# Expert blocks: per-tile expert weight selection moved from the Vector engine to the Scalar engine, with the waits around it rearranged

A Trainium2 kernel in raw Bass, reviewed for correctness before it was run.

## The reference

~~~python
import numpy as np
import jax
import jax.numpy as jnp
def _softmax(x, axis=-1):
    return jax.nn.softmax(x, axis=axis)
def _gelu(x):
    return jax.nn.gelu(x, approximate=True)
def _silu(x):
    return jax.nn.silu(x)
def _sigmoid(x):
    return jax.nn.sigmoid(x)
def _layernorm(x, axis=-1, eps=1e-05):
    m = jnp.mean(x, axis=axis, keepdims=True)
    v = jnp.var(x, axis=axis, keepdims=True)
    return (x - m) / jnp.sqrt(v + eps)
def _scatter_add(tgt, idx, src, axis=0):
    return tgt.at[idx].add(src)
def _segment_sum(src, seg, n):
    return jax.ops.segment_sum(src, seg, n)
kernel_name = 'mk_seq_postln_d2_jaxref_r8_4a9e5d'
def setup_inputs(seed: int=0):
    np.random.seed(seed)
    _w = jnp.asarray
    def _L0_attn_setup():
        import jax, jax.numpy as jnp
        import numpy as np
        import math
        HIDDEN = 128
        key = jax.random.key(seed)
        kx, kq, kk, kv = jax.random.split(key, 4)
        B, S, H = (4, 512, HIDDEN)
        scale = 1.0 / math.sqrt(H)
        x = jax.random.normal(kx, (B, S, H), dtype=jnp.float32)
        Wq = jax.random.normal(kq, (H, H), dtype=jnp.float32) * scale
        Wk = jax.random.normal(kk, (H, H), dtype=jnp.float32) * scale
        Wv = jax.random.normal(kv, (H, H), dtype=jnp.float32) * scale
        return {'x': x, 'Wq': Wq, 'Wk': Wk, 'Wv': Wv}
    _L0_attn_in = _L0_attn_setup()
    def _L0_ffn_setup():
        import jax, jax.numpy as jnp
        import numpy as np
        MIN_EXPERT_CAPACITY = 4
        CAPACITY_FACTOR = 1.0
        def _moe_forward(x, router_w, w1, b1, w2, b2):
            B, S, D = x.shape
            E = router_w.shape[1]
            G = 1
            T = B * S
            C = max(int(round(CAPACITY_FACTOR * T / E)), MIN_EXPERT_CAPACITY)
            xt = x.reshape(G, T, D)
            logits = jnp.einsum('gtd,de->gte', xt, router_w)
            probs = jax.nn.softmax(logits, axis=-1)
            gate = jnp.max(probs, axis=-1)
            idx = jnp.argmax(probs, axis=-1)
            emask = jax.nn.one_hot(idx, E, dtype=x.dtype)
            pos = jnp.cumsum(emask, axis=1) * emask - 1.0
            pos = pos.astype(jnp.int32)
            slot = jax.nn.one_hot(pos, C, dtype=x.dtype)
            dispatch = emask[..., None] * slot
            combine = dispatch * gate[..., None, None]
            expert_inputs = jnp.einsum('gtd,gtec->gecd', xt, dispatch)
            h = jax.nn.relu(jnp.einsum('gecd,edf->gecf', expert_inputs, w1) + b1[None, :, None, :])
            expert_outputs = jnp.einsum('gecf,efd->gecd', h, w2) + b2[None, :, None, :]
            out = jnp.einsum('gecd,gtec->gtd', expert_outputs, combine)
            return out.reshape(B, S, D)
        key = jax.random.key(seed)
        k0, k1, k2, k3 = jax.random.split(key, 4)
        B, S, D, E, F = (4, 256, 128, 8, 512)
        x = jax.random.normal(k0, (B, S, D), dtype=jnp.float32)
        router_w = jax.random.normal(k1, (D, E), dtype=jnp.float32) * D ** (-0.5)
        w1 = jax.random.normal(k2, (E, D, F), dtype=jnp.float32) * D ** (-0.5)
        b1 = jnp.zeros((E, F), dtype=jnp.float32)
        w2 = jax.random.normal(k3, (E, F, D), dtype=jnp.float32) * F ** (-0.5)
        b2 = jnp.zeros((E, D), dtype=jnp.float32)
        return {'x': x, 'router_w': router_w, 'w1': w1, 'b1': b1, 'w2': w2, 'b2': b2}
    _L0_ffn_in = _L0_ffn_setup()
    def _L1_attn_setup():
        import jax, jax.numpy as jnp
        import numpy as np
        B, L, D = (2, 256, 128)
        H, HD = (16, 64)
        LD = 32
        key = jax.random.key(seed)
        ks = jax.random.split(key, 6)
        s = lambda fan_in: 1.0 / np.sqrt(fan_in)
        x_bld = jax.random.normal(ks[0], (B, L, D), dtype=jnp.float32)
        Wq = jax.random.normal(ks[1], (D, H, HD), dtype=jnp.float32) * s(D)
        Wkv_down = jax.random.normal(ks[2], (D, LD), dtype=jnp.float32) * s(D)
        Wk_up = jax.random.normal(ks[3], (LD, H, HD), dtype=jnp.float32) * s(LD)
        Wv_up = jax.random.normal(ks[4], (LD, H, HD), dtype=jnp.float32) * s(LD)
        Wout = jax.random.normal(ks[5], (H, HD, D), dtype=jnp.float32) * s(H * HD)
        return {'x_bld': x_bld, 'Wq': Wq, 'Wkv_down': Wkv_down, 'Wk_up': Wk_up, 'Wv_up': Wv_up, 'Wout': Wout}
    _L1_attn_in = _L1_attn_setup()
    def _L1_ffn_setup():
        import jax, jax.numpy as jnp
        import numpy as np
        B, S, D, H, E = (4, 256, 128, 512, 8)
        key = jax.random.key(seed)
        ks = jax.random.split(key, 8)
        s_d = 1.0 / np.sqrt(D)
        s_h = 1.0 / np.sqrt(H)
        return {'x': jax.random.normal(ks[0], (B, S, D), dtype=jnp.float32), 'gate_w': jax.random.uniform(ks[1], (E, D), jnp.float32, -s_d, s_d), 'gate_b': jax.random.uniform(ks[2], (E,), jnp.float32, -s_d, s_d), 'w1': jax.random.uniform(ks[3], (E, H, D), jnp.float32, -s_d, s_d), 'b1': jax.random.uniform(ks[4], (E, H), jnp.float32, -s_d, s_d), 'w2': jax.random.uniform(ks[5], (E, D, H), jnp.float32, -s_h, s_h), 'b2': jax.random.uniform(ks[6], (E, D), jnp.float32, -s_h, s_h)}
    _L1_ffn_in = _L1_ffn_setup()
    _d = {'L0_attn_x': _L0_attn_in['x'], 'L0_attn_Wq': _L0_attn_in['Wq'], 'L0_attn_Wk': _L0_attn_in['Wk'], 'L0_attn_Wv': _L0_attn_in['Wv'], 'L0_ffn_router_w': _L0_ffn_in['router_w'], 'L0_ffn_w1': _L0_ffn_in['w1'], 'L0_ffn_b1': _L0_ffn_in['b1'], 'L0_ffn_w2': _L0_ffn_in['w2'], 'L0_ffn_b2': _L0_ffn_in['b2'], 'L1_attn_Wq': _L1_attn_in['Wq'], 'L1_attn_Wkv_down': _L1_attn_in['Wkv_down'], 'L1_attn_Wk_up': _L1_attn_in['Wk_up'], 'L1_attn_Wv_up': _L1_attn_in['Wv_up'], 'L1_attn_Wout': _L1_attn_in['Wout'], 'L1_ffn_gate_w': _L1_ffn_in['gate_w'], 'L1_ffn_gate_b': _L1_ffn_in['gate_b'], 'L1_ffn_w1': _L1_ffn_in['w1'], 'L1_ffn_b1': _L1_ffn_in['b1'], 'L1_ffn_w2': _L1_ffn_in['w2'], 'L1_ffn_b2': _L1_ffn_in['b2']}
    _x0 = _d['L0_attn_x']
    _d['L0_attn_x'] = jax.random.normal(jax.random.fold_in(jax.random.key(seed), 1), (2, 1024, 128), dtype=_x0.dtype)
    del _x0
    return _d
def reference(L0_attn_x, L0_attn_Wq, L0_attn_Wk, L0_attn_Wv, L0_ffn_router_w, L0_ffn_w1, L0_ffn_b1, L0_ffn_w2, L0_ffn_b2, L1_attn_Wq, L1_attn_Wkv_down, L1_attn_Wk_up, L1_attn_Wv_up, L1_attn_Wout, L1_ffn_gate_w, L1_ffn_gate_b, L1_ffn_w1, L1_ffn_b1, L1_ffn_w2, L1_ffn_b2):
    def _L0_attn_ref(x, Wq, Wk, Wv):
        import jax, jax.numpy as jnp
        import numpy as np
        import math
        HIDDEN = 128
        B, S, H = x.shape
        q = jnp.einsum('bsh,oh->bso', x, Wq)
        k = jnp.einsum('bsh,oh->bso', x, Wk)
        v = jnp.einsum('bsh,oh->bso', x, Wv)
        scores = jnp.einsum('bqh,bkh->bqk', q, k) / jnp.sqrt(jnp.float32(H))
        causal = jnp.tril(jnp.ones((S, S), dtype=bool))
        scores = jnp.where(causal[None, :, :], scores, -jnp.inf)
        att = jax.nn.softmax(scores, axis=-1)
        return jnp.einsum('bqk,bkh->bqh', att, v)
    def _L0_ffn_ref(x, router_w, w1, b1, w2, b2):
        import jax, jax.numpy as jnp
        import numpy as np
        MIN_EXPERT_CAPACITY = 4
        CAPACITY_FACTOR = 1.0
        def _moe_forward(x, router_w, w1, b1, w2, b2):
            B, S, D = x.shape
            E = router_w.shape[1]
            G = 1
            T = B * S
            C = max(int(round(CAPACITY_FACTOR * T / E)), MIN_EXPERT_CAPACITY)
            xt = x.reshape(G, T, D)
            logits = jnp.einsum('gtd,de->gte', xt, router_w)
            probs = jax.nn.softmax(logits, axis=-1)
            gate = jnp.max(probs, axis=-1)
            idx = jnp.argmax(probs, axis=-1)
            emask = jax.nn.one_hot(idx, E, dtype=x.dtype)
            pos = jnp.cumsum(emask, axis=1) * emask - 1.0
            pos = pos.astype(jnp.int32)
            slot = jax.nn.one_hot(pos, C, dtype=x.dtype)
            dispatch = emask[..., None] * slot
            combine = dispatch * gate[..., None, None]
            expert_inputs = jnp.einsum('gtd,gtec->gecd', xt, dispatch)
            h = jax.nn.relu(jnp.einsum('gecd,edf->gecf', expert_inputs, w1) + b1[None, :, None, :])
            expert_outputs = jnp.einsum('gecf,efd->gecd', h, w2) + b2[None, :, None, :]
            out = jnp.einsum('gecd,gtec->gtd', expert_outputs, combine)
            return out.reshape(B, S, D)
        return _moe_forward(x, router_w, w1, b1, w2, b2)
    def _L1_attn_ref(x_bld, Wq, Wkv_down, Wk_up, Wv_up, Wout):
        import jax, jax.numpy as jnp
        import numpy as np
        B, L, D = (2, 256, 128)
        H, HD = (16, 64)
        LD = 32
        q_blhd = jnp.einsum('bld,dhk->blhk', x_bld, Wq)
        latent_bll = jnp.einsum('bld,dc->blc', x_bld, Wkv_down)
        k_blhd = jnp.einsum('blc,chk->blhk', latent_bll, Wk_up)
        v_blhd = jnp.einsum('blc,chk->blhk', latent_bll, Wv_up)
        attn = jnp.einsum('bqhd,bkhd->bhqk', q_blhd, k_blhd) / jnp.sqrt(jnp.asarray(HD, dtype=x_bld.dtype))
        l = x_bld.shape[1]
        mask = (jnp.arange(l)[None, :] <= jnp.arange(l)[:, None])[None, None]
        neg_inf = jnp.finfo(attn.dtype).min
        attn = jax.nn.softmax(jnp.where(mask, attn, neg_inf), axis=-1)
        y_blhd = jnp.einsum('bhqk,bkhd->bqhd', attn, v_blhd)
        return jnp.einsum('bqhd,hdo->bqo', y_blhd, Wout)
    def _L1_ffn_ref(x, gate_w, gate_b, w1, b1, w2, b2):
        import jax, jax.numpy as jnp
        import numpy as np
        B, S, D, H, E = (4, 256, 128, 512, 8)
        b, s, d = x.shape
        xf = x.reshape(-1, d)
        logits = xf @ gate_w.T + gate_b
        top1 = jnp.argmax(logits, axis=-1)
        out = jnp.zeros_like(xf)
        n_experts = w1.shape[0]
        for e in range(n_experts):
            h = jax.nn.relu(xf @ w1[e].T + b1[e])
            y = h @ w2[e].T + b2[e]
            out = out + jnp.where((top1 == e)[:, None], y, jnp.zeros((), y.dtype))
        return out.reshape(b, s, d)
    x = L0_attn_x
    x = _layernorm(x + _L0_attn_ref(x, L0_attn_Wq, L0_attn_Wk, L0_attn_Wv), axis=-1)
    x = _layernorm(x + _L0_ffn_ref(x, L0_ffn_router_w, L0_ffn_w1, L0_ffn_b1, L0_ffn_w2, L0_ffn_b2), axis=-1)
    x = _layernorm(x + _L1_attn_ref(x, L1_attn_Wq, L1_attn_Wkv_down, L1_attn_Wk_up, L1_attn_Wv_up, L1_attn_Wout), axis=-1)
    x = _layernorm(x + _L1_ffn_ref(x, L1_ffn_gate_w, L1_ffn_gate_b, L1_ffn_w1, L1_ffn_b1, L1_ffn_w2, L1_ffn_b2), axis=-1)
    return x
_drawn_inputs = setup_inputs
def setup_inputs(seed=0):
    import zlib
    import numpy as np
    out = dict(_drawn_inputs(seed))
    spreads = {'L0_ffn_b1': (0.0, 0.1), 'L0_ffn_b2': (0.0, 0.1)}
    factors = {'L1_ffn_b1': 2.847}
    for name, (base, spread) in spreads.items():
        noise = np.random.default_rng([zlib.crc32(name.encode()), seed]).standard_normal(out[name].shape)
        drawn = base * np.exp(spread * noise) if base else spread * noise
        out[name] = jnp.asarray(drawn.astype(out[name].dtype))
    for name, factor in factors.items():
        out[name] = (out[name] * factor).astype(out[name].dtype)
    return out
~~~

## The kernel before

This version passed the check below.

Parts that the change does not touch are left out, as marked.

~~~python
from contextlib import ExitStack
import concourse.bass as bass
from concourse import mybir
ALU = mybir.AluOpType
ACT = mybir.ActivationFunctionType
AX = mybir.AxisListType
F32 = mybir.dt.float32
F16 = mybir.dt.float16
BF16 = mybir.dt.bfloat16
I32 = mybir.dt.int32
P = 128
D = 128
EPS = 1e-5
NEG = -1e38
KB = 4
def build(nc, x_tok_d, x_t_d, wq0, wk0, wv0_t, router, w1a_d, b1a_d, w2a_d, b2a_d,
          wq1_t, wkv, wku_t, wvu_t, wout, gate_w_t, gate_b, w1b_d, b1b_d, w2b_d, b2b_d,
          const_f_d, const_b_d, out_d):
    T = x_tok_d.shape[0]
    B = 2
    S = T // B
    NT = T // P
    NS = S // P
    E = router.shape[1]
    F = w1a_d.shape[2]
    FC = F // P
    W1 = F + FC
    H, HD, LD = wq1_t.shape[1], wq1_t.shape[0], wkv.shape[1]
    G = H * LD // P
    HG = H // G
    CAP = max(round(T / E), 4)
    TILES = (E * CAP // P, NT + E - 1)
    SCALE0, SCALE1 = float(D) ** -0.5, float(HD) ** -0.5
    ctx = ExitStack()
    with ctx:
        def sb(name, shape, dt=F32):
            return ctx.enter_context(nc.sbuf_tensor(name, shape, dt))
        def sem(name):
            return ctx.enter_context(nc.semaphore(name))
# ... lines 40 to 63 left out
        ones_f = sb("ones_f", [1, P])
        w1 = sb("w1", [P, E, W1])
        w2 = sb("w2", [P, E, FC, D])
        b2 = sb("b2", [1, E, D])
# ... lines 68 to 73 left out
        psum = ctx.enter_context(nc.psum_tensor("psum", [P, 8, 512], F32))
        rows_d = [nc.dram_tensor("rows0", [T, D + 1], F32, kind="Internal").ap(),
                  nc.dram_tensor("rows1", [T, D], F32, kind="Internal").ap()]
        x2_d = nc.dram_tensor("x2", [T, D], F32, kind="Internal").ap()
        q_d = nc.dram_tensor("q_parts", [2, H * LD, T], F16, kind="Internal").ap()
        s_small = sem("small_weights_in")
        s_x = sem("x_in")
        s_w = [sem("experts0_in"), sem("experts1_in")]
        s_heads = sem("head_weights_in")
        s_rows = [sem("rows0_stored"), sem("rows1_stored")]
        s_alone = sem("alone_stored")
        def load_experts(eng, layer):
            w1_d, b1_d, w2_d, b2_d = ((w1a_d, b1a_d, w2a_d, b2a_d), (w1b_d, b1b_d, w2b_d, b2b_d))[layer]
            eng.dma_start(w1[:, :, 0:F], w1_d.rearrange("e d f -> d e f")).then_inc(s_w[layer], 16)
            eng.dma_start(w1[:, :, F:W1], b1_d.rearrange("p (e c) -> p e c", c=FC)).then_inc(s_w[layer], 16)
            for e in range(E):
                eng.dma_start(w2[:, e], w2_d[e].rearrange("(c p) d -> p c d", p=P)).then_inc(s_w[layer], 16)
            eng.dma_start(b2[:], b2_d.rearrange("(o e) d -> o e d", o=1)).then_inc(s_w[layer], 16)
        EXPERT_LOADS = 16 * (3 + E)
        class Norm:
# ... lines 94 to 109 left out
            def apply(self, dve, c):
                dve.wait_ge(self.rstd, c + 1)
                for t in range(c * KB, (c + 1) * KB):
                    dve.tensor_scalar(self.dst[:, t, :], self.src[:, t, :], mv[:, t, 0:1], rstd[:, t:t + 1],
                                      ALU.subtract, ALU.mult).then_inc(self.done, 1)
        lg = sb("lg", [P, NT, E])
        top = sb("top", [P, NT])
# ... lines 117 to 144 left out
        class Route:
# ... lines 146 to 153 left out
            def turn(self, pe, c):
# ... lines 155 to 159 left out
                mm.then_inc(self.tr, 1)
            def copy(self, act, c):
                act.wait_ge(self.tr, c + 1)
                if c >= 1:
                    act.wait_ge(self.lg, c)
                nc.scalar.copy(xr[:], psum[:, self.bank, :]).then_inc(self.trc, 1)
            def logits(self, pe, c):
                pe.wait_ge(self.trc, c + 1)
# ... lines 168 to 174 left out
            def step(self, dve, ins):
                self.n += 1
                ins.then_inc(self.ch, 1)
                dve.wait_ge(self.ch, self.n)
            def choose(self, dve, c):
                ts = slice(c * KB, (c + 1) * KB)
                def wide(a):
# ... lines 182 to 185 left out
                self.step(dve, dve.tensor_tensor(hit[:, ts], lg[:, ts], wide(top[:, ts]), ALU.is_equal))
                self.step(dve, dve.tensor_tensor(cand[:, ts], hit[:, ts], rank[:, ts], ALU.mult))
                self.step(dve, dve.tensor_reduce(best[:, ts], cand[:, ts], AX.X, ALU.max))
                self.step(dve, dve.tensor_tensor(pick[:, ts], rank[:, ts], wide(best[:, ts]), ALU.is_equal))
# ... lines 190 to 214 left out
            def settle(self, dve, c):
# ... lines 216 to 220 left out
                dve.tensor_tensor(cnt[:, ts], psum[:, self.bank, at:at + KB * E].rearrange("p (t e) -> p t e", e=E),
                                  pick[:, ts], ALU.mult).then_inc(self.cntd, 1)
                if self.layer == 0:
                    dve.wait_ge(self.ex, c + 1)
# ... lines 225 to 231 left out
                self.step(dve, dve.scalar_tensor_tensor(low[:, ts], nth[:, ts], -float(P), count[:, ts],
                                                        ALU.mult, ALU.add))
                for t in range(c * KB, (c + 1) * KB):
                    ins = dve.tensor_scalar(hot_low[:, t, :], low_row, low[:, t:t + 1], None, ALU.is_equal)
# ... lines 236 to 238 left out
                held = CAP // P
                dve.scalar_tensor_tensor(high[:, ts], best[:, ts], -float(held), nth[:, ts], ALU.mult, ALU.add
                                         ).then_inc(self.ch, 1)
                self.step(dve, dve.tensor_scalar(over[:, ts], nth[:, ts], float(held), float(E * held),
                                                 ALU.is_gt, ALU.mult))
                self.n += 1
                dve.wait_ge(self.ch, self.n)
# ... lines 246 to 248 left out
            def high_rows(self, dve, ts, n):
                k = self.tiles
                self.step(dve, dve.tensor_tensor(in_tile[:, ts, 0:k],
                                                 tile_no[:, 0:k, 0].unsqueeze(1).broadcast_to((P, n, k)),
                                                 high[:, ts].unsqueeze(2).broadcast_to((P, n, k)), ALU.is_equal))
                dve.tensor_scalar(hot_high[:, ts, 0:k], in_tile[:, ts, 0:k], code_p, None, ALU.mult)
                dve.tensor_tensor(hot_high[:, ts, k:2 * k], in_tile[:, ts, 0:k],
                                  code_t[:, ts].unsqueeze(2).broadcast_to((P, n, k)), ALU.mult).then_inc(self.hot, n)
            def sum_table(self, pe):
                k = self.tiles
# ... lines 259 to 263 left out
            def take_table(self, dve):
                k = self.tiles
                dve.wait_ge(self.sum, 1)
                self.step(dve, dve.tensor_scalar(table_f[:, 0:k], psum[:, self.bank, k:2 * k], float(P), float(T),
                                                 ALU.mult, ALU.add))
                dve.tensor_tensor(table[:, 0:k], table_f[:, 0:k], psum[:, self.bank, 0:k], ALU.add
                                  ).then_inc(self.table, 1)
            def settle_all(self, dve):
# ... lines 272 to 282 left out
                self.step(dve, dve.tensor_scalar(offs[:], offs[:], -1.0, None, ALU.add))
                self.step(dve, dve.tensor_tensor(cnt[:], pick[:], offs[:].unsqueeze(1).broadcast_to((P, NT, E)), ALU.mult))
                self.step(dve, dve.tensor_reduce(high[:], cnt[:], AX.X, ALU.add))
                self.step(dve, dve.tensor_tensor(high[:], high[:], nth[:], ALU.add))
# ... lines 287 to 292 left out
        GROUPS = NT // KB
# ... lines 294 to 307 left out
        def attend0():
            c2 = ExitStack()
            with c2, nc.Block() as block:
                def sb2(name, shape, dt=F32):
                    return c2.enter_context(nc.sbuf_tensor(name, shape, dt))
# ... lines 313 to 329 left out
                TURNS = NT + 9
# ... lines 331 to 449 left out
                def _(act):
                    for c in range(T // 512):
                        act.wait_ge(s_v, c + 1)
                        nc.scalar.copy(v[:, c * KB:(c + 1) * KB, :],
                                       psum[:, c, :].rearrange("p (t d) -> p t d", d=D)).then_inc(s_vc, 1)
                    def exponentials(i):
# ... lines 456 to 463 left out
                    def copy_turned(i):
                        r = i % NS
                        for c in range(r // KB + 1):
# ... lines 467 to 469 left out
                            if i >= 2 and c == 0:
                                act.wait_ge(s_o, i - 1)
                            nc.scalar.copy(prob_t[:, i % 2, c * KB:c * KB + k, :],
                                           psum[:, 4 + n % 2, 0:k * P].rearrange("p (j q) -> p j q", q=P)
                                           ).then_inc(s_trc, 1)
                    exponentials(0)
                    for i in range(TURNS):
# ... lines 477 to 480 left out
                        for c in groups_due(i, 3):
                            route.copy(act, c)
                        for c in groups_due(i, 4):
                            route.exp(act, c)
                        if i == NT + 1:
                            act.wait_ge(s_hw, 1)
                            nc.scalar.copy(wqk[:], psum[:, 0, :]).then_inc(s_hwc, 1)
                            act.wait_ge(s_hw, 2)
                            nc.scalar.copy(wvo[:], psum[:, 1, :].rearrange("p (g d) -> p g d", d=D)).then_inc(s_hwc, 1)
                @block.vector
                def _(dve):
# ... lines 492 to 496 left out
                    def row_max(i):
# ... lines 498 to 501 left out
                        dve.wait_ge(s_m, i + 1)
                        dve.tensor_scalar(nm[:, i:i + 1], m[:, i:i + 1], -SCALE0, None, ALU.mult).then_inc(s_nm, 1)
                    def take(i):
                        dve.wait_ge(s_exp, i + 1)
# ... lines 506 to 508 left out
                        dve.scalar_tensor_tensor(pre[:, i, :], psum[:, 6, 0:D], rden[:, i:i + 1],
                                                 x0[:, i, :], ALU.mult, ALU.add).then_inc(norm.pre, 1)
                        norm.take(dve, i)
                    row_max(0)
                    for i in range(TURNS):
# ... lines 514 to 519 left out
                        for c in groups_due(i, 4):
                            route.choose(dve, c)
                        for c in groups_due(i, 5):
                            route.settle(dve, c)
# ... lines 524 to 530 left out
        def experts(layer, dst_d):
            tiles = TILES[layer]
            route = routes[layer]
            UN = 4
            W = (D + 1, D)[layer]
            c3 = ExitStack()
            with c3, nc.Block() as block:
                def sb3(name, shape, dt=F32):
                    return c3.enter_context(nc.sbuf_tensor(f"f{layer}_{name}", shape, dt))
# ... lines 540 to 543 left out
                keep = sb3("keep", [P, UN, W])
                w1_now = sb3("w1_now", [P, 2, W1])
                hid = sb3("hid", [P, 2, FC, P])
                summed = sb3("summed", [P, UN, D])
# ... lines 548 to 554 left out
                s_in = [sm(f"rows_in{w}") for w in range(UN)]
                s_out = [sm(f"scattered{w}") for w in range(UN)]
                (s_clear, s_ix, s_keep, s_tr, s_trc, s_w1, s_h, s_ra, s_rb, s_y, s_pre, s_bn, s_st, s_var, s_root, s_norm) = (
                    sm(n) for n in (
                        "rows_cleared", "index_in", "row_kept", "row_turned", "row_copied", "w1_chosen", "hidden", "relu_act",
                        "relu_dve", "out", "summed", "bn", "stats", "var", "root", "normed"))
                def there(t):
                    return not isinstance(t, int) or t < tiles
                def later(t, n):
                    return not isinstance(t, int) or t >= n
                def nth_of(t, k, off):
                    return t // UN if k is None else k + off // UN
                def expert_of(eng, t, k, off):
                    if layer == 0:
                        return t * P // CAP if k is None else (UN * P // CAP) * k + (off * P) // CAP
                    at = owner[0:1, t:t + 1] if k is None else owner[0:1, bass.ds(UN * k + off, 1)]
                    return eng.value_load(at, min_val=0, max_val=E - 1)
                def over_tiles(eng, body):
# ... lines 573 to 581 left out
                def _(pool):
                    last_token = pool.to_reg(T - 1)
                    def gather(w):
                        pool.indirect_dma_start(
                            rows[:, w, :], None, rows_d[layer], bass.IndirectOffsetOnAxis(ap=idx_in[:, w:w + 1], axis=0),
                            bounds_check=last_token, oob_is_err=False).then_inc(s_in[w], 16)
                    def scatter(w):
                        pool.indirect_dma_start(
                            dst_d, bass.IndirectOffsetOnAxis(ap=idx_out[:, w:w + 1], axis=0), normed[:, w, :], None,
                            bounds_check=last_token, oob_is_err=False).then_inc(s_out[w], 16)
                    pool.memset(rows[:], 0.0).then_inc(s_clear, 1)
                    pool.wait_ge(s_clear, 1)
# ... lines 594 to 600 left out
                    def take_root(t, w):
                        pool.wait_ge(s_var, t + 1)
                        pool.tensor_tensor(root[:, w:w + 1], var_e[:, w:w + 1], half[:, 0:1], ALU.pow
                                           ).then_inc(s_root, 1)
                    def step(t, k, off):
                        w = off % UN
                        if later(t, 1):
                            if there(t + UN):
                                pool.wait_ge(s_ix, t + UN + 1)
                                pool.wait_ge(s_keep, t + 1)
                            if later(t, 2):
                                pool.wait_ge(s_norm, t - 1)
                            take_root(t - 1, (w - 1) % UN)
                        else:
                            pool.wait_ge(s_ix, UN + 1)
                            pool.wait_ge(s_keep, 1)
                        if there(t + UN):
                            gather(w)
                        if later(t, 2):
                            scatter((w - 2) % UN)
                    over_tiles(pool, step)
                    pool.wait_ge(s_norm, tiles - 1)
                    take_root(tiles - 1, (tiles - 1) % UN)
                    scatter((tiles - 2) % UN)
                    pool.wait_ge(s_norm, tiles)
                    scatter((tiles - 1) % UN)
                    for w in range(UN):
                        pool.wait_ge(s_out[w], 16 * len(range(w, tiles, UN)))
                if layer == 0:
                    @block.sync
                    def _(sp):
                        store_alone(sp, GROUPS - 1)
                @block.tensor
                def _(pe):
                    pe.wait_ge(s_w[layer], EXPERT_LOADS)
                    def turn(t, k, off):
                        pe.wait_ge(s_in[off % UN], 16 * (nth_of(t, k, off) + 1))
                        if later(t, 2):
                            pe.wait_ge(s_trc, t - 1)
                        pe.transpose(psum[:, off % 2, 0:P], rows[:, off % UN, 0:D], ident).then_inc(s_tr, 1)
                    def hidden(t, k, off):
                        par = off % 2
                        pe.wait_ge(s_trc, t + 1)
                        pe.wait_ge(s_w1, t + 1)
                        if later(t, 2):
                            pe.wait_ge(s_ra, t - 1)
                            pe.wait_ge(s_rb, t - 1)
                        for c in range(FC):
                            mm = pe.matmul(psum[:, 2 + 2 * par + c % 2, (c // 2) * P:(c // 2 + 1) * P],
                                           w1_now[:, par, c * P:(c + 1) * P], rows_t[:, par, :],
                                           start=True, stop=True)
                        mm.then_inc(s_h, 1)
                    def out(t, k, off):
                        par = off % 2
                        e = expert_of(pe, t, k, off)
                        pe.wait_ge(s_ra, t + 1)
                        pe.wait_ge(s_rb, t + 1)
                        if later(t, 2):
                            pe.wait_ge(s_pre, t - 1)
                        dst_y = psum[:, 6 + par, 0:D]
                        for c in range(FC):
                            pe.matmul(dst_y, hid[:, par, c, :], w2[:, bass.ds(e, 1), c, :],
                                      start=(c == 0), stop=False)
                        mm = pe.matmul(dst_y, ones_f[:], b2[0:1, bass.ds(e, 1), :], start=False, stop=True)
                        mm.then_inc(s_y, 1)
                    turn(0, None, 0)
                    turn(1, None, 1)
                    hidden(0, None, 0)
                    def step(t, k, off):
                        if there(t + 1):
                            hidden(t + 1, k, off + 1)
                        if there(t + 2):
                            turn(t + 2, k, off + 2)
                        out(t, k, off)
                    over_tiles(pe, step)
                @block.scalar
                def _(act):
                    def copy_rows(t, k, off):
                        act.wait_ge(s_tr, t + 1)
                        if later(t, 2):
                            act.wait_ge(s_h, t - 1)
                        nc.scalar.copy(rows_t[:, off % 2, :], psum[:, off % 2, 0:P]).then_inc(s_trc, 1)
                        if later(t, UN):
                            act.wait_ge(s_pre, t - UN + 1)
                        nc.scalar.copy(keep[:, off % UN, :], rows[:, off % UN, :]).then_inc(s_keep, 1)
                    def relu(t, k, off):
                        par = off % 2
                        act.wait_ge(s_h, t + 1)
                        if later(t, 2):
                            act.wait_ge(s_y, t - 1)
                        for c in (0, 2):
                            ins = nc.scalar.activation(hid[:, par, c, :],
                                                       psum[:, 2 + 2 * par, (c // 2) * P:(c // 2 + 1) * P],
                                                       ACT.Relu, bias=w1_now[:, par, F + c:F + c + 1])
                        ins.then_inc(s_ra, 1)
                    copy_rows(0, None, 0)
                    copy_rows(1, None, 1)
                    relu(0, None, 0)
                    def step(t, k, off):
                        if there(t + 1):
                            relu(t + 1, k, off + 1)
                        if there(t + 2):
                            copy_rows(t + 2, k, off + 2)
                    over_tiles(act, step)
                @block.vector
                def _(dve):
                    def relu(t, k, off):
                        par = off % 2
                        dve.wait_ge(s_h, t + 1)
                        if later(t, 2):
                            dve.wait_ge(s_y, t - 1)
                        for c in (1, 3):
                            ins = dve.tensor_scalar(hid[:, par, c, :],
                                                    psum[:, 3 + 2 * par, (c // 2) * P:(c // 2 + 1) * P],
                                                    w1_now[:, par, F + c:F + c + 1], 0.0, ALU.add, ALU.max)
                        ins.then_inc(s_rb, 1)
                    def choose(t, k, off):
                        par = off % 2
                        e = expert_of(dve, t, k, off)
                        if later(t, 2):
                            dve.wait_ge(s_ra, t - 1)
                            dve.wait_ge(s_rb, t - 1)
                        dve.tensor_scalar(w1_now[:, par:par + 1, :], w1[:, bass.ds(e, 1), :], 1.0, None,
                                          ALU.mult).then_inc(s_w1, 1)
                    def column(k, off):
                        return table[:, off:off + 1] if k is None else table[:, bass.ds(UN * k + off, 1)]
                    def index_in(t, k, off):
                        if later(t, UN):
                            dve.wait_ge(s_tr, t - UN + 1)
                        dve.tensor_scalar(idx_in[:, off % UN:off % UN + 1], column(k, off), 1.0, None, ALU.mult
                                          ).then_inc(s_ix, 1)
                    def add_up(t, k, off):
                        w = off % UN
                        y = psum[:, 6 + off % 2, 0:D]
                        dve.wait_ge(s_y, t + 1)
                        dve.wait_ge(s_keep, t + 1)
                        if layer == 0:
                            dve.scalar_tensor_tensor(summed[:, w, :], y, keep[:, w, D:D + 1], keep[:, w, 0:D],
                                                     ALU.mult, ALU.add).then_inc(s_pre, 1)
                        else:
                            dve.tensor_tensor(summed[:, w, :], y, keep[:, w, :], ALU.add).then_inc(s_pre, 1)
                        dve.wait_ge(s_pre, t + 1)
                        dve.bn_stats(bn[:, w, :], summed[:, w, :]).then_inc(s_bn, 1)
                        if later(t, UN):
                            dve.wait_ge(s_out[w], 16 * nth_of(t, k, off))
                        dve.wait_ge(s_bn, t + 1)
                        dve.tensor_scalar(idx_out[:, w:w + 1], column(k, off), 1.0, None, ALU.mult)
                        dve.bn_aggr(mean[:, w, :], bn[:, w, :]).then_inc(s_st, 1)
                        dve.wait_ge(s_st, t + 1)
                        dve.tensor_scalar(var_e[:, w:w + 1], mean[:, w, 1:2], EPS, None, ALU.add).then_inc(s_var, 1)
                    def apply(t, k, off):
                        w = off % UN
                        dve.wait_ge(s_root, t + 1)
                        dve.tensor_scalar(normed[:, w, :], summed[:, w, :], mean[:, w, 0:1], root[:, w:w + 1],
                                          ALU.subtract, ALU.mult).then_inc(s_norm, 1)
                    dve.wait_ge(route.table, 1)
                    for t in range(4):
                        index_in(t, None, t)
                    if layer == 0:
                        for t in range(NT - KB, NT):
                            alone.take(dve, t)
                    dve.wait_ge(s_w[layer], EXPERT_LOADS)
                    choose(0, None, 0)
                    choose(1, None, 1)
                    if layer == 0:
                        alone.apply(dve, GROUPS - 1)
                    relu(0, None, 0)
                    def step(t, k, off):
                        if there(t + UN):
                            index_in(t + UN, k, off + UN)
                        if there(t + 1):
                            relu(t + 1, k, off + 1)
                        if later(t, 1):
                            apply(t - 1, k, off - 1)
                        if there(t + 2):
                            choose(t + 2, k, off + 2)
                        add_up(t, k, off)
                    over_tiles(dve, step)
                    apply(tiles - 1, None, tiles - 1)
        def attend1(src, dst):
            c2 = ExitStack()
            with c2:
                def sb2(name, shape, dt=F32):
                    return c2.enter_context(nc.sbuf_tensor("a1_" + name, shape, dt))
                def sm(name):
                    return sem("a1_" + name)
                lat = sb2("lat", [P, T], F16)
                latv = sb2("latv", [P, NT, 2 * LD + 2], F16)
                y_all = sb2("y_all", [P, NT, H * LD])
                Y1 = 2 * LD + 1
                with ExitStack() as c3, nc.Block() as block:
                    GC = KB * P
                    qh = c3.enter_context(nc.sbuf_tensor("a1_qh", [P, 2, G, GC], F16))
                    ql = c3.enter_context(nc.sbuf_tensor("a1_ql", [P, 2, G, GC], F16))
                    s_tr, s_trc, s_p, s_ph, s_pl, s_v, s_vh, s_vl, s_one = (sm(n) for n in (
                        "turned", "turned_copied", "projected", "high", "low", "latv", "latv_high", "latv_low", "ones"))
                    s_st = [sm("q_stored_a"), sm("q_stored_b")]
                    s_got = [sm(f"fetched{c}") for c in range(GROUPS)]
                    NJ = G + 1
                    @block.gpsimd
                    def _(pool):
                        pool.memset(latv[:, :, 2 * LD:2 * LD + 2], 1.0).then_inc(s_one, 1)
                    @block.tensor
                    def _(pe):
                        for c in range(GROUPS):
                            cols = slice(c * GC, (c + 1) * GC)
                            pe.wait_ge(s_got[c], 16)
                            if c >= 2:
                                pe.wait_ge(s_trc, c - 1)
                            for t in range(KB):
                                mm = pe.transpose(psum[:, c % 2, t * P:(t + 1) * P], src[:, c * KB + t, :], ident)
                            mm.then_inc(s_tr, 1)
                            pe.wait_ge(s_trc, c + 1)
                            for j in range(NJ):
                                n = NJ * c + j
                                if n >= 4:
                                    pe.wait_ge(s_pl, n - 3)
                                w = wkv_s[:].rearrange("p r c -> p (r c)") if j == 0 else wqk[:, (j - 1) * P:j * P]
                                pe.matmul(psum[:, 2 + n % 4, :], w, xt[:, cols], start=True, stop=True).then_inc(s_p, 1)
                            if c >= 2:
                                pe.wait_ge(s_vl, c - 1)
                            for t in range(KB):
                                mm = pe.matmul(psum[:, 6 + c % 2, t * LD:(t + 1) * LD],
                                               xt[:, (c * KB + t) * P:(c * KB + t + 1) * P], wkv_s[:, 0, :],
                                               start=True, stop=True)
                            mm.then_inc(s_v, 1)
                    def by_token(c):
                        return (latv[:, c * KB:(c + 1) * KB, :],
                                psum[:, 6 + c % 2, 0:KB * LD].rearrange("p (t c) -> p t c", c=LD))
                    @block.scalar
                    def _(act):
                        for c in range(GROUPS):
                            cols = slice(c * GC, (c + 1) * GC)
                            act.wait_ge(s_tr, c + 1)
                            nc.scalar.copy(xt[:, cols], psum[:, c % 2, :]).then_inc(s_trc, 1)
                            for j in range(NJ):
                                n = NJ * c + j
                                act.wait_ge(s_p, n + 1)
                                if c >= 2 and j == 1:
                                    act.wait_ge(s_st[c % 2], 32 * (c // 2))
                                hi = lat[:, cols] if j == 0 else qh[:, c % 2, j - 1, :]
                                nc.scalar.copy(hi, psum[:, 2 + n % 4, :]).then_inc(s_ph, 1)
                            act.wait_ge(s_v, c + 1)
                            hi, ps = by_token(c)
                            nc.scalar.copy(hi[:, :, 0:LD], ps).then_inc(s_vh, 1)
                    @block.vector
                    def _(dve):
                        def split(c):
                            cols = slice(c * GC, (c + 1) * GC)
                            for j in range(NJ):
                                n = NJ * c + j
                                dve.wait_ge(s_ph, n + 1)
                                if j == 0:
                                    for r in (1, 3):
                                        rs = slice(r * LD, (r + 1) * LD)
                                        ins = dve.tensor_tensor(lat[rs, cols], psum[rs, 2 + n % 4, :], lat[rs, cols],
                                                                ALU.subtract)
                                else:
                                    if c >= 2 and j == 1:
                                        dve.wait_ge(s_st[c % 2], 32 * (c // 2))
                                    ins = dve.tensor_tensor(ql[:, c % 2, j - 1, :], psum[:, 2 + n % 4, :],
# ... lines 862 to 880 left out
                with ExitStack() as c3, nc.Block() as block:
                    def sb3(name, shape, dt=F32):
                        return c3.enter_context(nc.sbuf_tensor("a1_" + name, shape, dt))
                    U = H * B
                    UN = 4
                    NE = 5
                    LAG = 3
# ... lines 888 to 901 left out
                    NP = len(pieces)
                    groups = [(0,)] + [(j, NS - j) for j in range(1, NS // 2)] + [(NS // 2,)]
                    NG = len(groups)
# ... lines 905 to 919 left out
                    def _(sp):
                        def load(u, w, h):
# ... lines 922 to 924 left out
                            for r in range(4):
                                sp.dma_start(q[r * LD:(r + 1) * LD, w, :],
                                             q_d[r // 2][bass.ds(h * LD, LD), b * S:(b + 1) * S]).then_inc(s_q[w], 16)
                        over_units(sp, load)
                    @block.tensor
# ... lines 930 to 1026 left out
                    def _(act):
                        def copy_sums(u, b):
                            if not early(u, 2):
                                act.wait_ge(s_y, u - 1)
                            act.wait_ge(s_pv, NG * (u + 1))
                            nc.scalar.copy(sums[:, b].rearrange("p (a i) c -> p a (i c)", a=2),
                                           psum[:, 6:8, 0:4 * Y1]).then_inc(s_sm, 1)
                        def unit(u, w, h):
# ... lines 1035 to 1053 left out
                    def _(dve):
# ... lines 1055 to 1066 left out
                        def diagonal(u, w, i):
# ... lines 1068 to 1071 left out
                            dve.tensor_scalar(diag[:, w, i, :], ident_b, nmax[:, w, i:i + 1], None,
                                              ALU.mult).then_inc(s_dg, 1)
                        def last_low(u, w):
                            dve.wait_ge(s_ex, NG * (u + 1))
# ... lines 1076 to 1082 left out
                        def output_scaled(u, b, h):
                            dve.wait_ge(s_wh, u + 1)
                            dve.wait_ge(s_rd, u + 1)
                            dve.tensor_tensor(y_all[:, b * NS:(b + 1) * NS, bass.ds(h * LD, LD)], whole[:],
                                              rden[:].unsqueeze(2).broadcast_to((P, NS, LD)), ALU.mult).then_inc(s_y, 1)
                        for u in range(2):
                            for n in range(NP):
# ... lines 1090 to 1119 left out
                with ExitStack() as c3, nc.Block() as block:
                    yt = c3.enter_context(nc.sbuf_tensor("a1_yt", [P, 2, G, P], F32))
                    s_tr, s_trc, s_o = (sm("o_" + n) for n in ("turned", "copied", "out"))
                    norm, route = norm2, route1
                    TURNS = NT + 9
# ... lines 1125 to 1157 left out
                    def _(act):
                        for t in range(TURNS):
                            if t < NT:
                                act.wait_ge(s_tr, t + 1)
                                if t >= 2:
                                    act.wait_ge(s_o, t - 1)
                                nc.scalar.copy(yt[:, t % 2], psum[:, t % 2, :].rearrange("p (g q) -> p g q", q=P)
                                               ).then_inc(s_trc, 1)
                            for c in groups_due(t, 3):
                                route.copy(act, c)
                    @block.vector
                    def _(dve):
                        for t in range(TURNS):
# ... lines 1171 to 1177 left out
                            for c in groups_due(t, 4):
                                route.choose(dve, c)
                            for c in groups_due(t, 5):
                                route.settle(dve, c)
# ... lines 1182 to 1191 left out
def constants(T, E, tiles):
    import numpy as np
    NT = T // P
    f = np.zeros((P, 4 * P + NT * E + E * NT + 32), np.float32)
    f[:, 0:P] = np.eye(P)
    f[:, P:P + NT * E] = np.tile(E - np.arange(E), NT)
    f[:, 2 * P:2 * P + E * NT] = np.tile(P * np.arange(NT), E)
# ... lines 1199 to 1205 left out
    b = np.concatenate([np.eye(P), np.ones((P, P)), (i[:, None] <= i[None, :]),
                        np.where(i[None, :] > i[:, None], NEG, 0.0),
                        np.where(i[:, None] > i[None, :], NEG, 0.0),
                        np.tile(i - (P - 1), (P, 1))], axis=1).astype(np.float32)
    return f, b
def kernel(**inputs):
# ... lines 1212 to 1217 left out
    E = a["L0_ffn_router_w"].shape[1]
# ... lines 1219 to 1238 left out
    args = [nc.dram_tensor(k, v.shape, mybir.dt.from_np(v.dtype), kind="ExternalInput").ap() for k, v in arrays.items()]
    out = nc.dram_tensor("out_dram", (B * S, Dm), F32, kind="ExternalOutput").ap()
# ... lines 1241 to 1244 left out
~~~

## The change

In both expert blocks the Vector engine carries the index copies, half of the relus, the residual sum and the layer norm, and it also copies each tile's 516-column expert weights into `w1_now`. The change hands that copy to the Scalar engine, which issues it two tiles ahead, after `copy_rows`. A wait on `s_rb` in the Scalar `relu` protects the biases that the Vector engine still reads. In `add_up` the scatter wait moves ahead of the sum, so it no longer sits inside the statistics chain.

~~~diff
--- before.py
+++ after.py
@@ -682,26 +682,35 @@
                         nc.scalar.copy(rows_t[:, off % 2, :], psum[:, off % 2, 0:P]).then_inc(s_trc, 1)
                         if later(t, UN):
                             act.wait_ge(s_pre, t - UN + 1)
                         nc.scalar.copy(keep[:, off % UN, :], rows[:, off % UN, :]).then_inc(s_keep, 1)
+                    def choose(t, k, off):
+                        e = expert_of(act, t, k, off)
+                        nc.scalar.copy(w1_now[:, off % 2:off % 2 + 1, :], w1[:, bass.ds(e, 1), :]).then_inc(s_w1, 1)
                     def relu(t, k, off):
                         par = off % 2
+                        if later(t, 1):
+                            act.wait_ge(s_rb, t)
                         act.wait_ge(s_h, t + 1)
                         if later(t, 2):
                             act.wait_ge(s_y, t - 1)
                         for c in (0, 2):
                             ins = nc.scalar.activation(hid[:, par, c, :],
                                                        psum[:, 2 + 2 * par, (c // 2) * P:(c // 2 + 1) * P],
                                                        ACT.Relu, bias=w1_now[:, par, F + c:F + c + 1])
                         ins.then_inc(s_ra, 1)
+                    act.wait_ge(s_w[layer], EXPERT_LOADS)
+                    choose(0, None, 0)
+                    choose(1, None, 1)
                     copy_rows(0, None, 0)
                     copy_rows(1, None, 1)
                     relu(0, None, 0)
                     def step(t, k, off):
                         if there(t + 1):
                             relu(t + 1, k, off + 1)
                         if there(t + 2):
                             copy_rows(t + 2, k, off + 2)
+                            choose(t + 2, k, off + 2)
                     over_tiles(act, step)
                 @block.vector
                 def _(dve):
                     def relu(t, k, off):
@@ -713,16 +722,8 @@
                             ins = dve.tensor_scalar(hid[:, par, c, :],
                                                     psum[:, 3 + 2 * par, (c // 2) * P:(c // 2 + 1) * P],
                                                     w1_now[:, par, F + c:F + c + 1], 0.0, ALU.add, ALU.max)
                         ins.then_inc(s_rb, 1)
-                    def choose(t, k, off):
-                        par = off % 2
-                        e = expert_of(dve, t, k, off)
-                        if later(t, 2):
-                            dve.wait_ge(s_ra, t - 1)
-                            dve.wait_ge(s_rb, t - 1)
-                        dve.tensor_scalar(w1_now[:, par:par + 1, :], w1[:, bass.ds(e, 1), :], 1.0, None,
-                                          ALU.mult).then_inc(s_w1, 1)
                     def column(k, off):
                         return table[:, off:off + 1] if k is None else table[:, bass.ds(UN * k + off, 1)]
                     def index_in(t, k, off):
                         if later(t, UN):
@@ -731,19 +732,19 @@
                                           ).then_inc(s_ix, 1)
                     def add_up(t, k, off):
                         w = off % UN
                         y = psum[:, 6 + off % 2, 0:D]
+                        if later(t, UN):
+                            dve.wait_ge(s_out[w], 16 * nth_of(t, k, off))
+                        dve.wait_ge(s_keep, t + 1)
                         dve.wait_ge(s_y, t + 1)
-                        dve.wait_ge(s_keep, t + 1)
                         if layer == 0:
                             dve.scalar_tensor_tensor(summed[:, w, :], y, keep[:, w, D:D + 1], keep[:, w, 0:D],
                                                      ALU.mult, ALU.add).then_inc(s_pre, 1)
                         else:
                             dve.tensor_tensor(summed[:, w, :], y, keep[:, w, :], ALU.add).then_inc(s_pre, 1)
                         dve.wait_ge(s_pre, t + 1)
                         dve.bn_stats(bn[:, w, :], summed[:, w, :]).then_inc(s_bn, 1)
-                        if later(t, UN):
-                            dve.wait_ge(s_out[w], 16 * nth_of(t, k, off))
                         dve.wait_ge(s_bn, t + 1)
                         dve.tensor_scalar(idx_out[:, w:w + 1], column(k, off), 1.0, None, ALU.mult)
                         dve.bn_aggr(mean[:, w, :], bn[:, w, :]).then_inc(s_st, 1)
                         dve.wait_ge(s_st, t + 1)
@@ -758,11 +759,8 @@
                         index_in(t, None, t)
                     if layer == 0:
                         for t in range(NT - KB, NT):
                             alone.take(dve, t)
-                    dve.wait_ge(s_w[layer], EXPERT_LOADS)
-                    choose(0, None, 0)
-                    choose(1, None, 1)
                     if layer == 0:
                         alone.apply(dve, GROUPS - 1)
                     relu(0, None, 0)
                     def step(t, k, off):
@@ -771,10 +769,8 @@
                         if there(t + 1):
                             relu(t + 1, k, off + 1)
                         if later(t, 1):
                             apply(t - 1, k, off - 1)
-                        if there(t + 2):
-                            choose(t + 2, k, off + 2)
                         add_up(t, k, off)
                     over_tiles(dve, step)
                     apply(tiles - 1, None, tiles - 1)
         def attend1(src, dst):
~~~

## The check

The check is the build for the chip, then a run in the instruction-level simulator with its race detector on. The run must end, and the outputs must be finite and agree with the reference within bounds. The ways it can end:

A. it passes
B. a data race: two accesses to the same memory (SBUF, PSUM or DRAM) that nothing orders, a PSUM bank conflict among them
C. a semaphore race: a wait that different increments can meet, or an increment or clear that is not ordered with a wait and can change what the wait sees
D. deadlock or hang: instructions wait on each other for ever, whether the build finds the cycle, the simulator stops, or the run times out
E. NaN or inf turns up in an output or on the way
F. wrong values: finite, but they differ from the reference by more than the check allows
G. a read of memory that was never written or still holds another tile's data, or an access out of bounds
H. the build refuses the kernel: no space, an operand or instruction that the hardware rules do not allow, or a check of the builder such as low-precision accumulation
I. the chip stops the program with an error

## The review, before the run

**`w1_now`, two slots, now written by Scalar `choose(t+2)`.** The slot was last used by tile t, which leaves three readers to close.
- PE `hidden(t)`: the preceding `relu(t+1)` waits `s_h >= t+2`, so `hidden(t)` is done.
- Vector `relu(t)`, which reads the bias columns: the new `act.wait_ge(s_rb, t)` inside `relu(t+1)` asks for t+1. That is exactly Vector tiles 0..t.
- Scalar `relu(t)`, whose bias is read on the writing engine: the old own-side wait has no counterpart. For t >= 1, `s_h >= t+2` requires `pe.wait_ge(s_w1, t + 2)`, hence `choose(t+1)`, which is issued after `relu(t)`.

For t = 0 that last chain is missing, because `choose(1)` and `copy_rows(1)` are both issued before `relu(0)`. Between `relu(0)` and `choose(2)` the Scalar engine waits `s_rb >= 1`, `s_h >= 2`, `s_tr >= 3` and `s_h >= 1`. None of these needs `s_ra >= 1`.

This pair is a write after a read on one in-order engine, with two activations and two copies between. The Trainium skill's "VectorE: DVE Perf Modes" page reports stale same-engine read-after-write. The reverse order is held by the strict FIFO queue: the earlier operand is streamed in before the later result comes out. This deserves the least trust, since a detector that ignores program order would report it.

**Read after write.** Scalar and Vector `relu(t)` read the bias after `s_h >= t+1`. That implies `s_w1 >= t+1`, so the copy has landed. The write-after-write between `choose(t)` and `choose(t+2)` closes through the same chain.

**`w1` and `owner`.** `act.wait_ge(s_w[layer], EXPERT_LOADS)` waits for all 11 loads, 176 counts, so a partial sum cannot satisfy it. The Vector engine no longer reads `w1`, so dropping its wait is sound. In layer 1 the Scalar engine loads `owner` without waiting on `route.table`. `owner` appears to be filled by the routing code of an earlier block. The kernel already relies on the block boundary: `pool.memset(rows[:], 0.0)` starts unguarded on storage reused from earlier blocks.

**Counts.** Two prologue calls, plus `choose(t+2)` guarded by `there(t + 2)`, give 16 `s_w1` increments in layer 0 and 23 in layer 1. This matches one `hidden` per tile. `s_w1` now has a single producer. `relu(0)` skips the `s_rb` wait through `later(t, 1)`.

**Deadlock.** Scalar step t needs Vector `relu(t)` (Vector step t-1), `hidden(t+1)` (first in PE step t) and `out(t-1)`. `hidden(t+1)` needs Scalar `choose(t+1)` and `copy_rows(t+1)` from Scalar step t-1, plus `s_ra` and `s_rb` at t. Vector step t-1 begins after `add_up(t-2)`, which needs `out(t-2)`. Every edge points backwards.

The earlier `s_out[w]` wait for tile t needs `scatter(t-4)` in Pool step t-2. That step needs `index_in(t+2)`, `add_up(t-3)`, `apply(t-4)` and `copy_rows(t-2)`. None needs the sum of tile t.

**Ordering lost on the Vector engine.** `summed[:, w]` is rewritten after `apply(t-4)` read it. The intervening `add_up` calls wait their own `s_pre`, `s_bn` and `s_st`, so this stays ordered. `normed`, `idx_out` and `var_e` are still behind `s_out[w]`. `alone.apply` waits `rstd` itself and never depended on the expert loads.

**PSUM.** Banks 0-1, 2-5 and 6-7 keep their users and their `s_trc`, `s_ra`/`s_rb` and `s_pre` guards. The weight copy is SBUF to SBUF.

**Shapes and numerics.** Both sides are [128, 1, 516] fp32, and the dynamic slice has the form the Vector copy used. The index range is unchanged. A Scalar copy in fp32 replaces a multiply by 1.0, so values do not move.

Chances: A 74, B 16, C 1, D 3, E 1, F 1, G 1, H 2, I 1.

Forecast: A.

## The result

The version failed with a data race.

~~~text
RaceCondition: Single-core race (core 0)
WRITE(f0_w1_now) without proper synchronization with prior op READ(f0_w1_now) which is Activation instruction #61, but this WRITE is only synchronized with Activation instructions through #59.
Prior Instruction I-1656 : ACT Activation wait:S[f0_hidden]>=1 out=[dt.float32@f0_hid_set:[[1024, 128], [1, 128]]] in=[dt.float32@psum_set+1024:[[4096, 128], [1, 128]], dt.float32@f0_w1_now_set+512:[[1032, 128], [1, 1]], 1, 0] func=ActivationFunctionType.Relu 
Current Instruction I-1666 : ACT TensorCopy out=[dt.float32@f0_w1_now_set:[[1032, 128], [1, 516]]] in=[dt.float32@w1_set+516:[[4128, 128], [1, 516]]]  update:S[f0_w1_chosen]++1
~~~

## The repair

A later version passed the same check. Against the failing version:

~~~diff
--- before.py
+++ after.py
@@ -683,18 +683,19 @@
                         if later(t, UN):
                             act.wait_ge(s_pre, t - UN + 1)
                         nc.scalar.copy(keep[:, off % UN, :], rows[:, off % UN, :]).then_inc(s_keep, 1)
                     def choose(t, k, off):
                         e = expert_of(act, t, k, off)
                         nc.scalar.copy(w1_now[:, off % 2:off % 2 + 1, :], w1[:, bass.ds(e, 1), :]).then_inc(s_w1, 1)
                     def relu(t, k, off):
                         par = off % 2
                         if later(t, 1):
+                            act.wait_ge(s_ra, t)
                             act.wait_ge(s_rb, t)
                         act.wait_ge(s_h, t + 1)
                         if later(t, 2):
                             act.wait_ge(s_y, t - 1)
                         for c in (0, 2):
                             ins = nc.scalar.activation(hid[:, par, c, :],
                                                        psum[:, 2 + 2 * par, (c // 2) * P:(c // 2 + 1) * P],
                                                        ACT.Relu, bias=w1_now[:, par, F + c:F + c + 1])
                         ins.then_inc(s_ra, 1)
~~~

## Why

**Where the message points.** `w1_now` is `[P, 2, W1]` with W1 = 512 + 4 = 516, so one partition row holds 1032 elements and slot 0 starts at element 0. The prior instruction reads `f0_w1_now_set+512` and waits for `S[f0_hidden]>=1`. It reads bias column F + 0 of slot 0, so it is the c = 0 activation of Scalar `relu(0)`.

The current instruction writes all 516 columns of slot 0 from `w1_set+516`, which is expert 1. In layer 0 the expert is `t * P // CAP` with CAP = 2048 / 8 = 256, so tiles 2 and 3 use expert 1. Slot 0 belongs to even tiles, so this is `choose(2)`, which Scalar issues in `step` for tile 0.

**The count.** Scalar issues these instructions in the expert block: `choose(0)`, `choose(1)`, the `rows_t` and `keep` copies of tile 0, the same two of tile 1, then the two activations of `relu(0)`. If #61 is the first of those activations, #60 is the `keep` copy of tile 1 and #59 is its `rows_t` copy. This takes the numbering to count data instructions only.

Between `relu(0)` and `choose(2)` Scalar waits for four things:
- `s_rb` >= 1, which is Vector `relu(0)`. That does not wait for `s_ra`.
- `s_h` >= 2, which is `hidden(1)`. That waits for `s_trc` >= 2 and `s_w1` >= 2.
- `s_tr` >= 3, which is `turn(2)`. That waits for `s_trc` >= 1.
- `s_h` >= 1, which is already covered.

The latest Scalar instruction any of these proves finished is the second increment of `s_trc`, the `rows_t` copy of tile 1. That is #59, as the tool says. `out(0)` does wait for `s_ra` >= 1, but PE issues it after `hidden(1)` and `turn(2)`, and Scalar does not wait for it here.

**The lines at fault.** The old Vector `choose` waited for `s_ra` and `s_rb` at t - 1, so it covered both engines' readers, its own included. The new `choose` has no wait. Of the two, only `act.wait_ge(s_rb, t)` survives, in `relu`. The reader that now shares the writer's engine lost its wait.

Later tiles are covered by the code, if a finished Scalar instruction counts for those issued before it, as the tool's "through #59" does. Before `choose(t+2)`, `relu(t+1)` waits for `s_h` >= t + 2. For t >= 1, that needs `s_w1` >= t + 2, an increment by `choose(t+1)`, which is issued after `relu(t)`. Tile 0 lacks this because the prologue issues `choose(1)` and `copy_rows(1)` before `relu(0)`.

**The repair.** The single added line, `act.wait_ge(s_ra, t)`, makes `relu(1)` wait for `s_ra` >= 1. That increment sits on the second activation of `relu(0)`, and the detector's "through" counting covers the first as well. `choose(2)` follows `relu(1)` on Scalar, so it is ordered.

This is a real completion wait on the reader, so it cures the missing order and does not merely hide it. By the chain above, it adds no needed order for this buffer in later tiles.

The moved `s_out` and `s_keep` waits in `add_up`, the dropped Vector wait on `s_w[layer]` and the `s_rb` wait stayed unchanged, and that version passed.

**Not settled.** Layer 1 runs the same code and has the same gap on paper, but the failing run stopped in layer 0. A narrower repair that waits only before `choose(2)` is not run.

## On a chip

Nothing shown settles whether a chip would be harmed. The Trainium skill's "PSUM — Partial Sum Buffer" page calls the ScalarE queue strict FIFO. Its "VectorE: DVE Perf Modes" page measures stale same-engine reads after writes, a ScalarE accumulator output among them, but not a write after a read. By the code, the second activation of `relu(0)`, two activations of `relu(1)` and two copies stand between the read and the write, so an overlap looks unlikely, but no semaphore excludes it.

## The review in hindsight

The review named the cause and chose another letter. It found the exact pair, noted that "the old own-side wait has no counterpart", saw that only tile 0 lacks the chain, and listed the Scalar waits with "None of these needs `s_ra >= 1`."

The step that went wrong is "The reverse order is held by the strict FIFO queue: the earlier operand is streamed in before the later result comes out." A FIFO queue fixes the order of issue. That the earlier read has finished was assumed, and so was that the race detector accepts issue order for a write after a read. The review even wrote that "a detector that ignores program order would report it", then gave B 16 and A 74.

The version before the change spoke against that assumption. Its Vector `choose` held `dve.wait_ge(s_rb, t - 1)`, a wait by the Vector engine on a semaphore its own `relu` increments, for the same kind of pair, its own bias read and its own later write. With that wait as the kernel's convention, "None of these needs `s_ra >= 1`" was already the result. The rest of the review's ordering and deadlock work agrees with the repaired version passing.

## What to carry to other kernels

When the writer of a reused buffer moves to another engine, list the readers again. Where both are compute instructions on the Scalar engine, as here, the one that now shares the writer's engine still needs a completion wait, a semaphore chain or an explicit drain, because this race detector did not accept issue order on the Scalar engine for a write after a read. Trace the prologue and first trip separately: a chain that covers every later trip can be missing where the prologue issues instructions in a different order. A wait on an engine's own semaphore is not redundant merely because that engine issues in order.
